# A change to a kernel

A Trainium2 kernel in Tile for eight cores. Each change is traced through the code before it is run; then its result is given, and at the end why.

## The inputs

From the reference program:

~~~python
kernel_name = 'mk_conv_preact_d2_conv_nhwc256_9b78ad'
~~~

The reference program's inputs, by name, type and shape, before any split over the cores:

~~~text
x: bfloat16 [32, 32, 64, 256]
L0_conv_z: bfloat16 [32, 256, 16]
L0_conv_W1: bfloat16 [16, 128]
L0_conv_b1: bfloat16 [128]
L0_conv_g1: bfloat16 [128]
L0_conv_be1: bfloat16 [128]
L0_conv_W2: bfloat16 [128, 12288]
L0_conv_b2: bfloat16 [12288]
L0_conv_Wb1: bfloat16 [16, 128]
L0_conv_bb1: bfloat16 [128]
L0_conv_gb1: bfloat16 [128]
L0_conv_beb1: bfloat16 [128]
L0_conv_Wb2: bfloat16 [128, 64]
L0_conv_bb2: bfloat16 [64]
L1_conv_z: bfloat16 [32, 256, 16]
L1_conv_W1: bfloat16 [16, 128]
L1_conv_b1: bfloat16 [128]
L1_conv_g1: bfloat16 [128]
L1_conv_be1: bfloat16 [128]
L1_conv_W2: bfloat16 [128, 12288]
L1_conv_b2: bfloat16 [12288]
L1_conv_Wb1: bfloat16 [16, 128]
L1_conv_bb1: bfloat16 [128]
L1_conv_gb1: bfloat16 [128]
L1_conv_beb1: bfloat16 [128]
L1_conv_Wb2: bfloat16 [128, 64]
L1_conv_bb2: bfloat16 [64]
~~~

## The kernel

This version passes the check below.

~~~python
from contextlib import ExitStack
from concourse import mybir
from concourse.libnrt import (PhysicalAddress, get_dma_mask_from_physical,
                              logical_to_physical_core_id)
from concourse.masks import make_identity
BF = mybir.dt.bfloat16
F32 = mybir.dt.float32
AF = mybir.ActivationFunctionType
ALU = mybir.AluOpType
AX = mybir.AxisListType
GROUPS = [list(range(8))]
EPS = 1e-5
NAMES = ("z", "W1", "b1", "g1", "be1", "W2", "b2", "Wb1", "bb1", "gb1", "beb1", "Wb2", "bb2")
def input_shard_spec():
    ax = ("core_a", "core_b", "hbm")
    return {"x": (None, ax, None, None),
            "L0_conv_z": (ax, None, None), "L1_conv_z": (ax, None, None)}
def kernel(tc, ins, outs):
    nc = tc.nc
    Kernel(tc, nc, ins, outs[0]).build()
class Kernel:
    def __init__(self, tc, nc, ins, out):
        self.tc, self.nc, self.ins, self.out = tc, nc, ins, out
    def use(self, eng, ns):
        self.load[eng] += ns
    def pick(self, act_ns, dve_ns):
        if self.only:
            return self.only
        e = "A" if self.load["A"] + act_ns <= self.load["D"] + dve_ns else "D"
        self.load[e] += act_ns if e == "A" else dve_ns
        return e
    def build(self):
        tc, nc = self.tc, self.nc
        self.load, self.only = {"A": 0.0, "D": 0.0}, None
        self.pid = nc.sync.partition_id()
        with ExitStack() as st:
            E = st.enter_context
            self.cp = E(tc.sbuf_pool(name="cp", bufs=1))
            self.wp = E(tc.sbuf_pool(name="wp", bufs=2))
            self.xtp = E(tc.sbuf_pool(name="xtp", bufs=2))
            self.xnp = E(tc.sbuf_pool(name="xnp", bufs=4))
            self.w2s = E(tc.sbuf_pool(name="w2s", bufs=2))
            self.w2pp = E(tc.sbuf_pool(name="w2pp", bufs=1))
            self.pp1 = E(tc.sbuf_pool(name="pp1", bufs=1))
            self.sp = E(tc.sbuf_pool(name="sp", bufs=2))
            self.pw = E(tc.psum_pool(name="pw", bufs=6))
            self.pc = E(tc.psum_pool(name="pc", bufs=1))
            self.img = [[nc.dram_tensor(f"img{b}{h}", [7, 32, 32, 256], BF, kind="Internal") for h in range(2)]
                        for b in range(2)]
            self.rows = [nc.dram_tensor(f"rows{i}", [32, 64, 256], BF, kind="Internal") for i in range(2)]
            self.btmp = [nc.dram_tensor(f"btmp{i}", [2, 4, 4, 32, 64], BF, kind="Internal") for i in range(2)]
            self.body()
    def body(self):
        tc, nc, cp = self.tc, self.nc, self.cp
        self.w2, self.par, self.wt, self.xT = {}, {}, {}, {}
        self.scale, self.nbias = {}, {}
        par0 = self.params(0)
        next(par0)
        self.idb = cp.tile([128, 128], BF, name="idb")
        make_identity(nc, self.idb[:])
        self.idf = cp.tile([128, 128], F32, name="idf")
        nc.gpsimd.tensor_copy(self.idf[:], self.idb[:])
        self.sel = cp.tile([128, 16, 128], BF, name="sel")
        for r in range(2):
            p0 = 64 * r
            for b in range(4):
                nc.gpsimd.tensor_copy(
                    self.sel[p0:p0 + 64, 4 * b:4 * b + 4].rearrange("p k (c s) -> p k c s", c=4),
                    self.idb[p0:p0 + 64, p0 + 16 * b:p0 + 16 * b + 16].rearrange("p (c k o) -> p k c o", c=4, o=1)
                    .broadcast_to([64, 4, 4, 32]))
        self.eps = cp.tile([128, 1], F32, name="eps")
        nc.vector.memset(self.eps[:], EPS)
        warm = self.sp.tile([128, 1], F32, name="warm")
        nc.scalar.activation(warm[:], self.eps[:], AF.Sqrt)
        nat = self.wp.tile([128, 64, 192], BF, name="w")
        w2 = self.ins["L0_conv_W2"][:, :].rearrange("h (i s) -> h i s", i=64)
        for k in range(2):
            nc.sync.dma_start(out=nat[:, 32 * k:32 * k + 32, :], in_=w2[:, 32 * k:32 * k + 32, :])
        list(par0)
        self.x = []
        xin = self.ins["x"]
        for b in range(4):
            t = cp.tile([128, 64, 64], BF, name=f"x{b}")
            self.x.append(t)
            for c in range(4):
                nc.sync.dma_start(out=t[32 * c:32 * c + 32], in_=xin[:, b, :, 64 * c:64 * c + 64])
        for q in range(4):
            self.w2[0, q] = self.w2pp.tile([128, 48, 64], BF, name=f"w2p{q}")
        def permute(q, h, e):
            self.copy(e, self.w2[0, q][:, :, 32 * h:32 * h + 32],
                      nat[:, 32 * h:32 * h + 32, 48 * q:48 * q + 48].rearrange("h i s -> h s i"))
        self.stats = cp.tile([128, 8, 4, 6], F32, name="st")
        h0 = list(self.hidden(0))
        g0, g1, xs = list(self.wgen(0)), list(self.wgen(1)), list(self.x_stats())
        E = mybir.EngineType
        with tc.manual_schedule(engines={E.PE, E.Activation, E.DVE}):
            self.mix(h0[:7])
            permute(0, 0, "A")
            permute(0, 1, "D")
            permute(1, 0, "A")
            for q in range(1, 4):
                permute(q, 1, "D")
            permute(2, 0, "A")
            permute(3, 0, "D")
            self.only = "A"
            self.mix(g0[:6])
            self.mix(h0[7:9])
            self.mix(g0[6:14], xs[:8])
            self.mix(h0[9:])
            self.mix(g0[14:], xs[8:])
            self.norm_pre(0)
            self.mix(g1[:4])
            self.only = None
            self.load = {"A": 0.0, "D": 0.0}
            self.norm_post(0)
            self.mix(self.make_xT(0, 0, True))
        list(self.params(1))
        h1 = list(self.hidden(1))
        for l in range(2):
            n = 4 * l
            last = l == 1
            if last:
                self.own(0)
                self.send(0)
                self.mix(g1, self.make_xT(l, 1))
                self.mix(self.conv(5, True), self.make_xT(l, 2))
                self.own(1)
                self.send(1)
                self.mix(self.wgen(6))
                self.mix(self.wgen(7), self.conv(6), self.make_xT(l, 3))
                self.own(2)
                land = self.wp.tile([128, 3, 2, 4096], BF, name="w")
                self.relay(land, [(2, 0), (2, 1), (2, 2)])
                self.mix(self.conv(7, True))
                land2 = self.wp.tile([128, 3, 2, 4096], BF, name="w")
                self.relay(land2, [(2, 3), (3, 0), (3, 1)], 3)
                self.relay(land, [(3, 2), (3, 3)])
            else:
                self.mix(self.conv(n), self.make_xT(l, 1), g1[4:])
                self.mix(self.wgen(2), self.conv(1), self.make_xT(l, 2), h1)
                self.mix(self.with_w2(self.wgen(3)), self.conv(2), self.make_xT(l, 3))
                g4 = list(self.wgen(4))
                self.mix(g4[:40], self.conv(3))
                g1 = list(self.wgen(5))
                with tc.manual_schedule(engines={E.PE, E.Activation, E.DVE}):
                    self.norm_pre(1)
                    self.only = "A"
                    self.mix(g4[40:44])
                    self.only = None
                    self.norm_post(1)
                    x1 = list(self.make_xT(1, 0, True))
                    x1[0]()
                    self.mix(g4[44:46])
                    self.mix(x1[1:])
                    self.mix(g4[46:])
                    self.mix(self.conv(4, True))
    def mix(self, *gens):
        items = [list(g) for g in gens]
        n = [len(i) for i in items]
        pos = [0] * len(items)
        while any(p < m for p, m in zip(pos, n)):
            k = min((j for j in range(len(items)) if pos[j] < n[j]), key=lambda j: (pos[j] + 0.5) / n[j])
            items[k][pos[k]]()
            pos[k] += 1
    def with_w2(self, gen):
        items = list(gen)
        per = len(items) // 4
        self.w2_load_next(0)
        self.w2_load_next(1)
        for i, f in enumerate(items):
            yield f
            if (i + 1) % per == 0:
                yield (lambda q=(i + 1) // per - 1: self.w2_next(q))
    def w2_load_next(self, q):
        w2 = self.ins["L1_conv_W2"][:, :].rearrange("h (i s) -> h i s", i=64)
        t = self.w2s.tile([128, 64, 48], BF, name="w2s")
        self.nc.sync.dma_start(out=t[:], in_=w2[:, :, 48 * q:48 * q + 48])
        self.w2["nat", q] = t
    def w2_next(self, q):
        t = self.w2["nat", q]
        self.w2[1, q] = self.w2pp.tile([128, 48, 64], BF, name=f"w2p{q}")
        self.nc.gpsimd.tensor_copy(self.w2[1, q][:], t[:].rearrange("h i s -> h s i"))
        if q < 2:
            self.w2_load_next(q + 2)
    def copy(self, eng, out, in_):
        nc = self.nc
        if eng == "A":
            nc.scalar.activation(out, in_, AF.Copy)
        elif eng == "D":
            nc.vector.tensor_copy(out, in_)
        else:
            nc.gpsimd.tensor_copy(out, in_)
    def params(self, l):
        nc, cp, p1 = self.nc, self.cp, self.pp1
        g = lambda n: self.ins[f"L{l}_conv_{n}"]
        q = nc.scalar if l == 0 else nc.sync
        z = p1.tile([128, 8, 17], BF, name=f"z{l}")
        w1 = p1.tile([17, 256], BF, name=f"w1{l}")
        gb = p1.tile([128, 4], BF, name=f"gb{l}")
        gf = p1.tile([128, 4], F32, name=f"gf{l}")
        b2 = p1.tile([128, 192], BF, name="b2")
        b2r = cp.tile([128, 3, 64], BF, name=f"b2r{l}")
        wb2 = p1.tile([128, 64], BF, name=f"wb2{l}")
        bb2 = p1.tile([128, 64], BF, name=f"bb2{l}")
        nc.vector.memset(z[:, :, 16:17], 1.0)
        self.par[l] = dict(z=z, w1=w1, gf=gf, gb=gb)
        row = lambda n: g(n)[:].rearrange("(o n) -> o n", o=1)
        col = lambda n: g(n)[:].rearrange("(n o) -> n o", o=1)
        nc.sync.dma_start(out=z[:, :, 0:16], in_=g("z")[:, :, :].rearrange("b l a -> (b l) a").rearrange("(p k) a -> p k a", p=128))
        q.dma_start(out=w1[0:16, 0:128], in_=g("W1")[:, :])
        q.dma_start(out=w1[16:17, 0:128], in_=row("b1"))
        q.dma_start(out=gb[:, 0:1], in_=col("g1"))
        q.dma_start(out=gb[:, 1:2], in_=col("be1"))
        nc.sync.dma_start(out=w1[0:16, 128:256], in_=g("Wb1")[:, :])
        nc.sync.dma_start(out=w1[16:17, 128:256], in_=row("bb1"))
        nc.sync.dma_start(out=gb[:, 2:3], in_=col("gb1"))
        nc.sync.dma_start(out=gb[:, 3:4], in_=col("beb1"))
        yield
        for r in range(2):
            nc.gpsimd.dma_start(out=b2[64 * r:64 * r + 64], in_=g("b2")[:].rearrange("(i s) -> i s", i=64))
        nc.gpsimd.dma_start(out=wb2[:], in_=g("Wb2")[:, :])
        nc.gpsimd.dma_start(out=bb2[:], in_=row("bb2").broadcast_to([128, 64]))
        for k in range(3):
            nc.gpsimd.tensor_copy(b2r[:, 2 - k, :], b2[:, k:192:3])
        self.par[l].update(b2r=b2r, wb2=wb2, bb2=bb2)
    def hidden(self, l):
        nc, cp, sp, p1 = self.nc, self.cp, self.sp, self.pp1
        P = self.par[l]
        zT = self.w2s.tile([17, 8, 128], BF, name="w2s")
        hT = [cp.tile([128, 128, 8], BF, name=f"hT{l}"), self.w2s.tile([128, 128, 8], BF, name="w2s")]
        P["hT"] = hT[0][:].rearrange("p n k -> p (n k)").rearrange("p (b c t) -> p b c t", b=4, c=4)
        hb = hT[1][:].rearrange("p n k -> p (n k)").rearrange("p (m n) -> p m n", m=8)
        held = {}
        def trans():
            pz = self.pw.tile([128, 8, 128], BF, name="pw")
            for k in range(8):
                nc.tensor.transpose(pz[0:17, k, :], P["z"][:, k, :], self.idb[:])
            nc.vector.tensor_copy(zT[:], pz[0:17])
        def first(j, e):
            ph = self.pw.tile([128, 4, 128], F32, name="pw")
            mv = sp.tile([128, 4, 2], F32, name="mv")
            rstd = sp.tile([128, 4], F32, name="rstd")
            s6 = sp.tile([128, 4, 6], F32, name="s6")
            for k in range(4):
                nc.tensor.matmul(ph[:, k, :], zT[:, 4 * e + k, :], P["w1"][:, 128 * j:128 * j + 128], start=True, stop=True)
            for k in range(4):
                nc.vector.bn_stats(s6[:, k, :], ph[:, k, :])
            for k in range(4):
                nc.vector.bn_aggr(mv[:, k, :], s6[:, k, :])
            nc.scalar.activation(rstd[:], mv[:, :, 1], AF.Sqrt, bias=self.eps[:])
            held[j, e] = ph, mv, rstd
            self.use("D", 1100)
        def second(j, e):
            ph, mv, rstd = held[j, e]
            if e == 0:
                nc.vector.tensor_copy(P["gf"][:, 2 * j:2 * j + 2], P["gb"][:, 2 * j:2 * j + 2])
            nc.vector.reciprocal(rstd[:], rstd[:])
            hn = sp.tile([128, 4, 128], BF, name="hn")
            pt = self.pw.tile([128, 4, 128], BF, name="pw")
            for k in range(4):
                nc.vector.tensor_scalar(hn[:, k, :], ph[:, k, :], mv[:, k, 0:1], rstd[:, k:k + 1], ALU.subtract, ALU.mult)
                nc.tensor.transpose(pt[:, k, :], hn[:, k, :], self.idb[:])
            nc.scalar.activation(hT[j][:, :, 4 * e:4 * e + 4].rearrange("p n k -> p k n"), pt[:], AF.Relu,
                                 scale=P["gf"][:, 2 * j:2 * j + 1], bias=P["gf"][:, 2 * j + 1:2 * j + 2])
            self.use("D", 1700)
            self.use("A", 660)
        def bias():
            pb = self.pw.tile([128, 512], F32, name="pw")
            for kk in range(8):
                nc.tensor.matmul(pb[:, 64 * kk:64 * kk + 64], hb[:, kk, :], P["wb2"][:], start=True, stop=True)
            bs = self.w2s.tile([128, 8, 64], BF, name="w2s")
            nc.vector.tensor_tensor(bs[:], pb[:].rearrange("p (k o) -> p k o", k=8),
                                    P["bb2"][:].rearrange("p (k o) -> p k o", k=1).broadcast_to([128, 8, 64]), ALU.add)
            for ch in range(2):
                for r in range(2):
                    p0 = 64 * ch + 32 * r
                    for b in range(4):
                        nc.sync.dma_start(out=self.btmp[l][r, b, ch::2].rearrange("c p o -> p c o"),
                                          in_=bs[p0:p0 + 32, 2 * b:2 * b + 2, :])
            bm = cp.tile([128, 512], BF, name=f"bm{l}")
            nc.sync.dma_start(out=bm[:], in_=self.btmp[l][:, :, :, :, :].rearrange("r b c p o -> (r b c p o)")
                              .rearrange("(n f) -> n f", f=512))
            P["bm"] = bm
        yield trans
        for j in range(2):
            for e in range(2):
                yield (lambda j=j, e=e: first(j, e))
            for e in range(2):
                yield (lambda j=j, e=e: second(j, e))
        yield bias
    def wgen(self, n):
        nc = self.nc
        l, b = divmod(n, 4)
        P = self.par[l]
        def group(o0, k):
            if o0 == 0 and k == 0:
                self.wt[n] = self.wp.tile([128, 128, 3, 64], BF, name="w")
            ps = self.pw.tile([128, 4, 128], F32, name="pw")
            wq = self.w2[l, o0 // 16]
            for s in range(4):
                sl = 3 * (o0 % 16 + s) + k
                for r in range(2):
                    nc.tensor.matmul(ps[64 * r:64 * r + 64, s, :], wq[:, sl, :],
                                     P["hT"][:, b, :, 32 * r:32 * r + 32],
                                     start=True, stop=True, skip_group_check=True)
            self.copy(self.pick(478, 602), self.wt[n][:, :, k, o0:o0 + 4].rearrange("p q o -> p o q"), ps[:])
        for o0 in range(0, 64, 4):
            for k in range(3):
                yield (lambda o0=o0, k=k: group(o0, k))
    def conv(self, n, alone=False):
        nc = self.nc
        l, b = divmod(n, 4)
        P = self.par[l]
        st = {}
        def taps(j):
            return max(j - 1, 0), min(j + 1, 7)
        def shared(blk):
            xT = self.xT[l, b]
            if alone and blk % 2:
                ps = st[blk] = [self.pw.tile([128, 512], F32, name="pw") for r in range(2)]
            else:
                ps = st[blk] = [self.pc.tile([128, 512], F32, name=f"pc{r}") for r in range(2)]
            b2 = P["b2r"][:].rearrange("p k o -> p (k o)")
            for r in range(2):
                p0 = 64 * r
                nc.tensor.matmul(ps[r][:], self.sel[p0:p0 + 64, 4 * b + blk, :], P["bm"][p0:p0 + 64, :], start=True, stop=False,
                                 tile_position=(p0, 0), skip_group_check=True)
            for j in range(-1, 9):
                lo, hi = taps(j)
                k0 = 1 - j + lo
                for r in range(2):
                    p0 = 64 * r
                    nc.tensor.matmul(ps[r][:, 64 * lo:64 * hi + 64], xT[p0:p0 + 64, 8 * blk + j + 1, :],
                                     b2[p0:p0 + 64, 64 * k0:64 * (k0 + hi - lo + 1)], start=False, stop=False,
                                     tile_position=(p0, 0), skip_group_check=True)
        def own(blk, part):
            xT = self.xT[l, b]
            ps = st[blk]
            wv = self.wt[n][:].rearrange("p q k o -> p (q k o)")
            q0 = 8 * blk
            for j in (range(-1, 4), range(4, 9))[part]:
                lo, hi = taps(j)
                m = hi - lo + 1
                for c in range(4):
                    for r in range(2):
                        p0 = 64 * r
                        if not 0 <= 64 * c + 32 * r + q0 + j < 256:
                            continue
                        off = (32 * c + q0 + lo) * 192 + (j - lo + 1) * 64
                        if off + 128 * m <= 24576:
                            rhs = wv[p0:p0 + 64, off:off + 128 * m].rearrange("p (m o) -> p m o", m=m)[:, :, 0:64]
                        else:
                            rhs = wv[p0:p0 + 64, off - 64:off - 64 + 128 * m].rearrange("p (m o) -> p m o", m=m)[:, :, 64:128]
                        nc.tensor.matmul(ps[r][32 * c:32 * c + 32, 64 * lo:64 * hi + 64],
                                         xT[p0:p0 + 64, q0 + j + 1, 32 * c:32 * c + 32], rhs, start=False, stop=False,
                                         tile_position=(p0, 32 * c), skip_group_check=True)
            if part == 1:
                for r in range(2):
                    t0 = 32 * r + q0
                    xs = self.x[b][:, :, t0:t0 + 8]
                    nc.vector.tensor_tensor(xs, ps[r][:].rearrange("p (v o) -> p o v", v=8), xs, ALU.add)
                    self.use("D", 602)
                if l == 0:
                    for r in range(2):
                        t0 = 32 * r + q0
                        nc.vector.bn_stats(self.stats[:, t0 // 8, b, :], self.x[b][:, :, t0:t0 + 8])
                        self.use("D", 602)
        for blk in range(4):
            yield (lambda blk=blk: (shared(blk), own(blk, 0)))
            yield (lambda blk=blk: own(blk, 1))
    def x_stats(self):
        def one(b, g):
            self.nc.vector.bn_stats(self.stats[:, g, b, :], self.x[b][:, :, 8 * g:8 * g + 8])
            self.use("D", 602)
        for b in range(4):
            for g in range(8):
                yield (lambda b=b, g=g: one(b, g))
    def norm_pre(self, l):
        tc, nc, cp, sp = self.tc, self.nc, self.cp, self.sp
        mv = sp.tile([128, 8, 2], F32, name="gmv")
        for g in range(8):
            nc.vector.bn_aggr(mv[:, g, :], self.stats[:, g].rearrange("p b s -> p (b s)"))
        sm = sp.tile([128, 16], F32, name="gsm")
        nc.vector.tensor_tensor(sm[:, 8:16], mv[:, :, 0], mv[:, :, 0], ALU.mult)
        nc.vector.tensor_tensor(sm[:, 8:16], sm[:, 8:16], mv[:, :, 1], ALU.add)
        nc.vector.tensor_copy(sm[:, 0:8], mv[:, :, 0])
        pt = self.pw.tile([128, 512], F32, name="pw")
        nc.tensor.transpose(pt[0:16, 0:128], sm[:], self.idf[:])
        mine = cp.tile([16, 4], F32, name=f"mine{l}")
        nc.vector.tensor_reduce(mine[:], pt[0:16, 0:128].rearrange("p (c s) -> p c s", c=4), AX.X, ALU.add)
        self.every = cp.tile([16, 8, 4], F32, name=f"every{l}")
        with tc.collective(replica_groups=GROUPS, shared_outs=[self.every[:]], sems=1) as cc:
            (recv,) = cc.sems
            cc.remote_dma_broadcast_einops(self.every[:], mine[:], remote_sem=recv, repeat="R p f -> S p R f")
            cc.wait_inc(recv, 16, acquire=[self.every[:]])
    def norm_post(self, l):
        nc, cp, sp = self.nc, self.cp, self.sp
        red = sp.tile([16, 4], F32, name="gred")
        nc.vector.tensor_reduce(red[:], self.every[:].rearrange("p r c -> p c r"), AX.X, ALU.add)
        rx = self.pp1.tile([16, 4, 32], F32, name="grx")
        nc.vector.tensor_copy(rx[:], red[:].rearrange("p (c o) -> p c o", o=1).broadcast_to([16, 4, 32]))
        pa = self.pw.tile([128, 512], F32, name="pw")
        nc.tensor.matmul(pa[:, 0:16], rx[:].rearrange("p c s -> p (c s)"), self.idf[0:16, 0:16], start=True, stop=True)
        s = sp.tile([128, 16], F32, name="gs")
        nc.vector.tensor_scalar(s[:], pa[:, 0:16], 1.0 / 256, None, ALU.mult)
        v = sp.tile([128, 8], F32, name="gv")
        nc.vector.tensor_tensor(v[:], s[:, 0:8], s[:, 0:8], ALU.mult)
        nc.vector.tensor_tensor(v[:], s[:, 8:16], v[:], ALU.subtract)
        nc.vector.tensor_scalar(v[:], v[:], 0.0, None, ALU.max)
        sc = cp.tile([128, 8], F32, name=f"gsc{l}")
        nb = cp.tile([128, 8], F32, name=f"gnb{l}")
        nc.scalar.activation(sc[:], v[:], AF.Sqrt, bias=self.eps[:])
        nc.vector.reciprocal(sc[:], sc[:])
        nc.vector.scalar_tensor_tensor(nb[:], s[:, 0:8], -1.0, sc[:], ALU.mult, ALU.mult)
        self.scale[l], self.nbias[l] = sc, nb
    def make_xT(self, l, b, fast=False):
        nc = self.nc
        sc, nb = self.scale[l], self.nbias[l]
        def halo(xn, t, dst):
            xT = self.xT[l, b]
            ph = self.pw.tile([128, 128], BF, name="pw")
            for r in range(2):
                nc.tensor.transpose(ph[64 * r:64 * r + 64, :], xn[:, t, 1 - r, :], self.idb[:])
            if dst == 0:
                nc.vector.tensor_copy(xT[0:64, 0, 32:128], ph[0:64, 0:96])
                nc.vector.tensor_copy(xT[64:128, 0, :], ph[64:128, :])
                nc.vector.memset(xT[0:64, 0, 0:32], 0.0)
            else:
                nc.vector.tensor_copy(xT[64:128, 33, 0:96], ph[64:128, 32:128])
                nc.vector.tensor_copy(xT[0:64, 33, :], ph[0:64, :])
                nc.vector.memset(xT[64:128, 33, 96:128], 0.0)
        held = {}
        def scaled(tg):
            if tg == 0:
                self.xT[l, b] = self.xtp.tile([128, 34, 128], BF, name="xT")
            xn = held[tg] = self.xnp.tile([128, 8, 2, 64], BF, name="xn")
            for r in range(2):
                g = 4 * r + tg
                src = self.x[b][:, :, 8 * g:8 * g + 8].rearrange("p i t -> p t i")
                e = "DADADADD"[2 * tg + r] if fast else "D"
                self.use(e, 456 if e == "D" else 710)
                if e == "A":
                    nc.scalar.activation(xn[:, :, r, :], src, AF.Identity, bias=nb[:, g:g + 1], scale=sc[:, g:g + 1])
                else:
                    nc.vector.tensor_scalar(xn[:, :, r, :], src, sc[:, g:g + 1], nb[:, g:g + 1], ALU.mult, ALU.add)
        def turned(tg):
            xn = held[tg]
            pt = self.pw.tile([128, 8, 128], BF, name="pw")
            for t in range(8):
                nc.tensor.transpose(pt[:, t, :], xn[:, t].rearrange("p r i -> p (r i)"), self.idb[:])
            self.copy("ADAA"[tg] if fast else self.pick(904, 602), self.xT[l, b][:, 1 + 8 * tg:9 + 8 * tg, :], pt[:])
        if fast:
            yield (lambda: [scaled(tg) for tg in range(4)])
            yield (lambda: [turned(tg) for tg in range(4)])
            yield (lambda: halo(held[3], 7, 0))
            yield (lambda: halo(held[0], 0, 33))
        else:
            for tg in range(4):
                yield (lambda tg=tg: scaled(tg))
                yield (lambda tg=tg: (turned(tg), halo(held[0], 0, 33) if tg == 0 else halo(held[3], 7, 0) if tg == 3 else None))
    def routes(self, cc):
        for arm in self.tc.SwitchCoreId([mybir.EngineType.Pool], n=128):
            rank = arm.logical % 8
            base = arm.logical - rank
            dst = logical_to_physical_core_id(base, arm.node_id_4, trn_type="TRN2")
            pa = PhysicalAddress.from_phys(dst, node_id=arm.node_id_4)
            to = dict(remote_sem=cc.sems[0], pid=pa.pnc, routing_id=pa.rid,
                      dma_engine_mask=get_dma_mask_from_physical(int(arm) % 128, dst))
            incs = 0
            for k in range(1, 8):
                src = logical_to_physical_core_id(base + k, arm.node_id_4, trn_type="TRN2")
                incs += bin(get_dma_mask_from_physical(src, dst)).count("1")
            yield rank, to, incs
    def own(self, b):
        with self.tc.If(self.pid == 0) as first:
            for c in range(4):
                self.nc.sync.dma_start(out=self.out[:, b, :, 64 * c:64 * c + 64], in_=self.x[b][32 * c:32 * c + 32])
        if b < 2:
            return
        with first.Else():
            for c in range(4):
                self.nc.sync.dma_start(out=self.rows[b - 2][:, :, 64 * c:64 * c + 64], in_=self.x[b][32 * c:32 * c + 32])
    def send(self, b):
        tc, nc = self.tc, self.nc
        img = self.img[b]
        with tc.collective(replica_groups=GROUPS, shared_outs=[i[:, :, :, :] for i in img], sems=2, stream=f"img{b}") as cc:
            for rank, to, incs in self.routes(cc):
                if rank == 0:
                    cc.wait_entry_barrier(synchronizes=[])
                for h in range(2):
                    to["remote_sem"] = cc.sems[h]
                    for c in range(4 if rank else 0):
                        cc.remote_dma(img[h][rank - 1, :, :, 64 * c:64 * c + 64],
                                      self.x[b][32 * c:32 * c + 32, 32 * h:32 * h + 32, :], **to)
                    if rank == 0:
                        cc.wait_inc(cc.sems[h], 4 * incs, acquire=[img[h][:, :, :, :]])
        for h in range(2):
            with tc.If(self.pid == 0):
                for k in range(1, 8):
                    nc.sync.dma_start(out=self.out[:, 4 * k + b, 32 * h:32 * h + 32, :], in_=img[h][k - 1])
    def relay(self, land, parts, own=None):
        tc, nc = self.tc, self.nc
        if own is not None:
            self.own(own)
        with tc.collective(replica_groups=GROUPS, shared_outs=[land[:, k] for k in range(len(parts))], sems=len(parts),
                           stream="land", alternate_barrier_sems=True) as cc:
            for rank, to, incs in self.routes(cc):
                p0 = 32 * (rank % 4)
                if rank == 0:
                    cc.wait_entry_barrier(synchronizes=[])
                for k, (b, q) in enumerate(parts):
                    to["remote_sem"] = cc.sems[k]
                    if rank:
                        cc.remote_dma(land[p0:p0 + 32, k, rank // 4, :],
                                      self.rows[b - 2][:, 16 * q:16 * q + 16, :].rearrange("s o l -> s (o l)"), **to)
                    else:
                        cc.wait_inc(cc.sems[k], incs, acquire=[land[:, k]])
        for k, (b, q) in enumerate(parts):
            with tc.If(self.pid == 0):
                for r in range(1, 8):
                    p0 = 32 * (r % 4)
                    nc.sync.dma_start(out=self.out[:, 4 * r + b, 16 * q:16 * q + 16, :].rearrange("s o l -> s (o l)"),
                                      in_=land[p0:p0 + 32, k, r // 4, :])
~~~

## The check

Each version is built for the chip and then run in the instruction-level simulator with its race detector on. The run must end, and the outputs must be finite and agree with the reference within bounds. A version can fail by a data race, a semaphore race, a deadlock, NaN or inf, wrong values, a read of memory that it has not written, or a refusal by the build. The simulator fills memory that was never written with NaN and refuses most reads of bytes that still belong to an earlier tile. Tile gives a tile its slot at its first write; tiles of one tag take their slots in the order in which the code first writes them, while other ready work may be reordered; a deadlock over slots is found when the kernel is built. The race detector takes semaphore waits and drains, with what follows from them, as order. Queue order serves between TensorE's matmuls and transposes, except in the row-tile case below; on another engine it does not order a compute instruction's write after an earlier compute instruction's read, whatever the distance. It also counts as data races, when nothing orders them, two engines on one PSUM bank and 32-partition quadrant, reads included; two matmuls from different row tiles of one tiling mode into one bank and quadrant; and two Pool instructions in which different Q7 cores both read or both write the same 16 partitions, the cores being counted from each operand's start partition. A wait on an engine's compute instruction covers its earlier compute instructions. Most reads of SBUF or PSUM bytes last written under another tensor's name are refused, padding included.

## Change 1, to the kernel above

~~~diff
--- before.py
+++ after.py
@@ -45,9 +45,6 @@
             self.sp = E(tc.sbuf_pool(name="sp", bufs=2))
             self.pw = E(tc.psum_pool(name="pw", bufs=6))
             self.pc = E(tc.psum_pool(name="pc", bufs=1))
-            self.img = [[nc.dram_tensor(f"img{b}{h}", [7, 32, 32, 256], BF, kind="Internal") for h in range(2)]
-                        for b in range(2)]
-            self.rows = [nc.dram_tensor(f"rows{i}", [32, 64, 256], BF, kind="Internal") for i in range(2)]
             self.btmp = [nc.dram_tensor(f"btmp{i}", [2, 4, 4, 32, 64], BF, kind="Internal") for i in range(2)]
             self.body()
     def body(self):
@@ -120,21 +117,18 @@
             n = 4 * l
             last = l == 1
             if last:
-                self.own(0)
-                self.send(0)
+                self.relay(0)
                 self.mix(g1, self.make_xT(l, 1))
-                self.mix(self.conv(5, True), self.make_xT(l, 2))
-                self.own(1)
-                self.send(1)
-                self.mix(self.wgen(6))
-                self.mix(self.wgen(7), self.conv(6), self.make_xT(l, 3))
-                self.own(2)
-                land = self.wp.tile([128, 3, 2, 4096], BF, name="w")
-                self.relay(land, [(2, 0), (2, 1), (2, 2)])
+                self.mix(self.conv(5, True))
+                self.relay(1)
+                self.mix(self.wgen(6), self.make_xT(l, 2))
+                self.open_w(7)
+                self.open_xT(l, 3)
+                self.mix(self.conv(6, True))
+                self.relay(2)
+                self.mix(self.wgen(7), self.make_xT(l, 3))
                 self.mix(self.conv(7, True))
-                land2 = self.wp.tile([128, 3, 2, 4096], BF, name="w")
-                self.relay(land2, [(2, 3), (3, 0), (3, 1)], 3)
-                self.relay(land, [(3, 2), (3, 3)])
+                self.relay(3)
             else:
                 self.mix(self.conv(n), self.make_xT(l, 1), g1[4:])
                 self.mix(self.wgen(2), self.conv(1), self.make_xT(l, 2), h1)
@@ -288,13 +282,17 @@
             for e in range(2):
                 yield (lambda j=j, e=e: second(j, e))
         yield bias
+    def open_w(self, n):
+        self.wt[n] = self.wp.tile([128, 128, 3, 64], BF, name="w")
+    def open_xT(self, l, b):
+        self.xT[l, b] = self.xtp.tile([128, 34, 128], BF, name="xT")
     def wgen(self, n):
         nc = self.nc
         l, b = divmod(n, 4)
         P = self.par[l]
         def group(o0, k):
-            if o0 == 0 and k == 0:
-                self.wt[n] = self.wp.tile([128, 128, 3, 64], BF, name="w")
+            if n not in self.wt:
+                self.open_w(n)
             ps = self.pw.tile([128, 4, 128], F32, name="pw")
             wq = self.w2[l, o0 // 16]
             for s in range(4):
@@ -431,8 +429,8 @@
                 nc.vector.memset(xT[64:128, 33, 96:128], 0.0)
         held = {}
         def scaled(tg):
-            if tg == 0:
-                self.xT[l, b] = self.xtp.tile([128, 34, 128], BF, name="xT")
+            if (l, b) not in self.xT:
+                self.open_xT(l, b)
             xn = held[tg] = self.xnp.tile([128, 8, 2, 64], BF, name="xn")
             for r in range(2):
                 g = 4 * r + tg
@@ -464,60 +462,41 @@
             base = arm.logical - rank
             dst = logical_to_physical_core_id(base, arm.node_id_4, trn_type="TRN2")
             pa = PhysicalAddress.from_phys(dst, node_id=arm.node_id_4)
-            to = dict(remote_sem=cc.sems[0], pid=pa.pnc, routing_id=pa.rid,
-                      dma_engine_mask=get_dma_mask_from_physical(int(arm) % 128, dst))
-            incs = 0
+            to = dict(pid=pa.pnc, routing_id=pa.rid, dma_engine_mask=get_dma_mask_from_physical(int(arm) % 128, dst))
+            incs = [0]
             for k in range(1, 8):
                 src = logical_to_physical_core_id(base + k, arm.node_id_4, trn_type="TRN2")
-                incs += bin(get_dma_mask_from_physical(src, dst)).count("1")
+                incs.append(bin(get_dma_mask_from_physical(src, dst)).count("1"))
             yield rank, to, incs
-    def own(self, b):
-        with self.tc.If(self.pid == 0) as first:
-            for c in range(4):
-                self.nc.sync.dma_start(out=self.out[:, b, :, 64 * c:64 * c + 64], in_=self.x[b][32 * c:32 * c + 32])
-        if b < 2:
-            return
-        with first.Else():
-            for c in range(4):
-                self.nc.sync.dma_start(out=self.rows[b - 2][:, :, 64 * c:64 * c + 64], in_=self.x[b][32 * c:32 * c + 32])
-    def send(self, b):
+    def relay(self, b):
         tc, nc = self.tc, self.nc
-        img = self.img[b]
-        with tc.collective(replica_groups=GROUPS, shared_outs=[i[:, :, :, :] for i in img], sems=2, stream=f"img{b}") as cc:
+        lw = self.wp.tile([128, 6, 4096], BF, name="w")
+        lx = self.xtp.tile([128, 34, 128], BF, name="xT")
+        cols = [lw[:, c] for c in range(6)] + [lx[:].rearrange("p a b -> p (a b)")[:, 0:4096]]
+        with tc.collective(replica_groups=GROUPS, shared_outs=cols, sems=7, stream="land", alternate_barrier_sems=True) as cc:
             for rank, to, incs in self.routes(cc):
                 if rank == 0:
                     cc.wait_entry_barrier(synchronizes=[])
-                for h in range(2):
-                    to["remote_sem"] = cc.sems[h]
-                    for c in range(4 if rank else 0):
-                        cc.remote_dma(img[h][rank - 1, :, :, 64 * c:64 * c + 64],
-                                      self.x[b][32 * c:32 * c + 32, 32 * h:32 * h + 32, :], **to)
+                for c in range(7):
+                    due = 0
+                    for g in range(4):
+                        q, r = divmod(4 * c + g, 7)
+                        r += 1
+                        due += 4 * incs[r]
+                        if rank == r:
+                            dst = cols[c][32 * g:32 * g + 32].rearrange("p (o l) -> p o l", o=16)
+                            for w in range(4):
+                                cc.remote_dma(dst[:, :, 64 * w:64 * w + 64],
+                                              self.x[b][32 * w:32 * w + 32, 16 * q:16 * q + 16, :],
+                                              remote_sem=cc.sems[c], **to)
                     if rank == 0:
-                        cc.wait_inc(cc.sems[h], 4 * incs, acquire=[img[h][:, :, :, :]])
-        for h in range(2):
+                        cc.wait_inc(cc.sems[c], due, acquire=[cols[c]])
+        with tc.If(self.pid == 0):
+            for c in range(4):
+                nc.sync.dma_start(out=self.out[:, b, :, 64 * c:64 * c + 64], in_=self.x[b][32 * c:32 * c + 32])
+        for c in range(7):
             with tc.If(self.pid == 0):
-                for k in range(1, 8):
-                    nc.sync.dma_start(out=self.out[:, 4 * k + b, 32 * h:32 * h + 32, :], in_=img[h][k - 1])
-    def relay(self, land, parts, own=None):
-        tc, nc = self.tc, self.nc
-        if own is not None:
-            self.own(own)
-        with tc.collective(replica_groups=GROUPS, shared_outs=[land[:, k] for k in range(len(parts))], sems=len(parts),
-                           stream="land", alternate_barrier_sems=True) as cc:
-            for rank, to, incs in self.routes(cc):
-                p0 = 32 * (rank % 4)
-                if rank == 0:
-                    cc.wait_entry_barrier(synchronizes=[])
-                for k, (b, q) in enumerate(parts):
-                    to["remote_sem"] = cc.sems[k]
-                    if rank:
-                        cc.remote_dma(land[p0:p0 + 32, k, rank // 4, :],
-                                      self.rows[b - 2][:, 16 * q:16 * q + 16, :].rearrange("s o l -> s (o l)"), **to)
-                    else:
-                        cc.wait_inc(cc.sems[k], incs, acquire=[land[:, k]])
-        for k, (b, q) in enumerate(parts):
-            with tc.If(self.pid == 0):
-                for r in range(1, 8):
-                    p0 = 32 * (r % 4)
-                    nc.sync.dma_start(out=self.out[:, 4 * r + b, 16 * q:16 * q + 16, :].rearrange("s o l -> s (o l)"),
-                                      in_=land[p0:p0 + 32, k, r // 4, :])
+                for g in range(4):
+                    q, r = divmod(4 * c + g, 7)
+                    nc.sync.dma_start(out=self.out[:, 4 * (r + 1) + b, 16 * q:16 * q + 16, :].rearrange("s o l -> s (o l)"),
+                                      in_=cols[c][32 * g:32 * g + 32])
~~~

### Trace

1. The hunks in order.
   - `build` drops the DRAM tensors `img` and `rows`; `btmp` stays.
   - The `last` branch replaces `own`/`send`/old `relay` by `relay(0)` to `relay(3)`, moves `make_xT(l, 2)` and `make_xT(l, 3)` later, runs `conv(6, True)`, and calls `open_w(7)` and `open_xT(l, 3)` early.
   - `open_w` and `open_xT` are new, and `wgen` and `scaled` open a tile only if its key is absent (tags "w" and "xT", two slots each).
   - `routes` drops `remote_sem` from `to` and makes `incs` a list.
   - The new `relay(b)` takes one "w" tile and one "xT" tile as seven landing columns with seven semaphores, sends SBUF to SBUF, and writes `out` on core 0.

2. Leftover names. Do any readers of `img`, `rows`, `own` or `send` remain? All were in removed methods or in the removed part of the branch. The `own` inside `conv` is a local function. `to` now has no `remote_sem`, and each call gives `remote_sem=cc.sems[c], **to`, so no keyword appears twice. Closed.

3. Space. `lw` is 6 × 4096 × 2 = 49152 bytes; `wt` is 128 × 3 × 64 × 2 = 49152. `lx` has the shape of `xT`, 34 × 128 × 2 = 8704. No tag grows.

4. Piece map, with i = 4c + g.
   - c=0 gives i=0..3: q=0, ranks 1 to 4.
   - c=1 gives i=4..7: q=0 ranks 5, 6, 7, then q=1 rank 1.
   - c=3 gives i=12..15: q=1 ranks 6 and 7, then q=2 ranks 1 and 2.
   - c=6 gives i=24..27: q=3 ranks 4 to 7.

   The 28 pieces are 7 ranks × 4 quarters, each once. The sender does `r += 1` before comparing, while the output loop keeps the remainder and writes `4 * (r + 1) + b`. Piece 7 is rank 1, quarter 1 in both, so it lands in image 4 + b at rows 16 to 31. The map agrees.

5. Layout. `x[b]` holds partition 32w+s, row o, column l, loaded from `xin[:, b, :, 64 * c:64 * c + 64]`. A destination of [32, 4096] is viewed as [32, 16, 256], and `dst[:, :, 64 * w:64 * w + 64]` takes [32, 16, 64]. Shapes match, and four w fill all 256 columns. The output `s o l -> s (o l)` is contiguous over 16 × 256 = 4096. Partitions are stepped through dim 0 alone on both SBUF sides, as the Trainium skill's DMA page demands. Values are right.

6. Unwritten bytes. `lx` has 4352 elements per partition, and only 0:4096 are landed. Are the last 256 read? `cols[6]` is cut to `[:, 0:4096]` and every output of a landed piece reads `cols[c]`, so no. Each column gets four groups of 32 partitions, all 128. A later `xT` tile in that slot is written afresh: rows 1 to 32 by `turned`, and rows 0 and 33 by `halo` with its memsets.

7. Semaphore counts. The removed code waited `4 * incs` for four sends from each of seven sources, so each send adds the popcount of its source's mask. The new `due` adds `4 * incs[r]` for each of four pieces, and each piece is four sends on `cc.sems[c]`. `incs = [0]` followed by seven appends puts source k at index k. With at most 16 engines, `due` is at most 256, below the old bound of 4 × 7 × 16 = 448. Counts meet exactly.

8. Could increments of relay b+1 reach `cc.sems[c]` while rank 0 still waits in relay b? Rank 0 waits on all seven columns inside relay b, and runs `cc.wait_entry_barrier` in every relay. Every rank 1 to 7 has 16 sends per relay, so none skips the exchange. The barrier semaphores alternate: relays 0 and 2 share one set, 1 and 3 the other. A core reaching relay 2's barrier has passed relay 1's, which each peer signals after relay 0. The barrier's internals are not printed; the removed code already ran three collectives in sequence on this stream with the same option. Nothing printed opens a semaphore race.

9. Source data. Is `x[b]` final at its send? `conv(4)` ends inside the manual block before `relay(0)`; `conv(5, True)`, `conv(6, True)` and `conv(7, True)` each precede their relay. The last write is `tensor_tensor(xs, ...)` in `own(blk, 1)`; afterwards the sends and the output DMAs only read. The statistics were consumed in `norm_pre(1)`. Closed.

10. "w" slots, by first write: wt4, lw0, wt5, lw1, wt6, lw2, wt7, lw3. `open_w(7)` makes wt7's tile before lw2, but the first write of wt7 comes in `wgen(7)`, after `relay(2)`. Does this close a cycle? lw2 can take lw1's slot after its output DMAs, or wt6's after `conv(6)`; both precede `relay(2)`. wt7 then takes the remaining slot, whose last user is also earlier. lw3 needs lw2 or wt7 released, after `relay(2)` or `conv(7)`. Every need points backwards. Even if wt7 took a slot at `open_w`, lw1's slot would serve, leaving wt6's to lw2 after `conv(6)`.

11. "xT" slots: xT(1,0), lx0, xT(1,1), lx1, xT(1,2), lx2, xT(1,3), lx3. Of the "w" and "xT" tiles `conv(6)` reads only xT(1,2) and wt6, and halos come from the same image's `xn`. xT(1,3) needs xT(1,2) after `conv(6)`, or lx1 or lx2 after its outputs. Moving `make_xT(l, 2)` after `relay(1)` is what puts xT(1,2) behind lx1. Again every need points backwards.

12. Cross-core cycle? Core 0's Pool blocks until all ranks send x[b]. A sender needs its own conv b+4 and core 0's readiness, which needs core 0's slots. Work on PE, ACT and DVE after relay b never feeds that same relay, and the changed branch puts no compute on Pool. No cycle.

13. PSUM. `conv(6, True)` takes two "pw" banks for odd blocks and "pc" for even ones, one bank for each r, so row tiles stay in separate banks. "pw" has six; this conv runs with nothing mixed in, and its banks are released by the DVE add. `wgen(6)` with `make_xT(l, 2)` takes banks that are each evacuated in the same step.

14. Remote writes and reuse. Landing columns are disjoint in bytes, within a column by 32-partition group and by 64-element column strip. Core 0's reads follow `acquire=[cols[c]]`; later tiles in those slots wait for the output DMAs through Tile's tracking. Each send has 32 × 16 = 512 runs of 128 bytes, 16 sends per rank, against 8 sends of 1024 before: descriptor load is unchanged. The core-0 copy of `x[b]` into image b and the 28 pieces write disjoint parts of `out`, and cover all 32 images over four relays.

15. Weighing. No fault was met in counts, layout, slot order or lifetimes. The riskiest new access is the landing in `lx`, an "xT" slot just read by matmuls; it closes on `shared_outs=cols` with the entry barrier, and on `acquire=[cols[c]]` for the reads. The remaining doubt is the builder's handling of seven semaphores on one stream, which no printed line refuses. The forecast is a pass.

Verdict before the run: it passes the check (chance of passing: 82 in 100).

### Result

The version was refused by the build.

~~~text
AssertionError: expected contiguous dims after the partition dim: ap=[[24576, 32], [256, 16], [1, 64]]
~~~

## Trying a fix

The build wants every dimension after the partition one to be contiguous and prints `ap=[[24576, 32], [256, 16], [1, 64]]`. The step 24576 is 6 × 4096, the row of `lw`, so this is the landing side in `relay`: `dst` views 4096 elements as 16 rows of 256, and `dst[:, :, 64 * w:64 * w + 64]` takes 64 of each 256. The source slice of `x[b]` steps 64 over runs of 64 and is contiguous. The change's strided `dst` set the fault off; `lx` columns have the same slip. A repair that keeps the four sends into these tiles must give each one run of 16 × 64 = 1024 elements per partition. Landing strip `w` at `1024 * w` does so in both tiles. The interleaving then belongs to the output copies, local DMAs that may stride in DRAM.

~~~diff
--- before.py
+++ after.py
@@ -485,8 +485,7 @@
                         due += 4 * incs[r]
                         if rank == r:
-                            dst = cols[c][32 * g:32 * g + 32].rearrange("p (o l) -> p o l", o=16)
                             for w in range(4):
-                                cc.remote_dma(dst[:, :, 64 * w:64 * w + 64],
-                                              self.x[b][32 * w:32 * w + 32, 16 * q:16 * q + 16, :],
+                                cc.remote_dma(cols[c][32 * g:32 * g + 32, 1024 * w:1024 * w + 1024],
+                                              self.x[b][32 * w:32 * w + 32, 16 * q:16 * q + 16, :].rearrange("p o l -> p (o l)"),
                                               remote_sem=cc.sems[c], **to)
                     if rank == 0:
@@ -499,4 +498,6 @@
                 for g in range(4):
                     q, r = divmod(4 * c + g, 7)
-                    nc.sync.dma_start(out=self.out[:, 4 * (r + 1) + b, 16 * q:16 * q + 16, :].rearrange("s o l -> s (o l)"),
-                                      in_=cols[c][32 * g:32 * g + 32])
+                    for w in range(4):
+                        nc.sync.dma_start(out=self.out[:, 4 * (r + 1) + b, 16 * q:16 * q + 16, 64 * w:64 * w + 64],
+                                          in_=cols[c][32 * g:32 * g + 32, 1024 * w:1024 * w + 1024]
+                                          .rearrange("p (o l) -> p o l", o=16))
~~~

Both sides of each send become 32 partitions by 1024 contiguous elements, in `lw` and `lx` alike. Four sends per piece remain, so `due` is unchanged, and tile sizes stay. The output copies keep strip, row and column in order, with four copies per piece. The refusal hid everything after it: slot order, seven semaphores reused by four relays on stream "land", and their ordering across cores remain untested, which is the larger risk. Chance of passing: 70 in 100.

The patched version passed the check.

The run confirms that flat landing strips of 1024 elements and the slots pass the build, and that counts and values then pass the simulator; it was not run on a chip. The patch cures the fault for the check and keeps the direct sends, four per piece. It gives up whole-row output copies: each relay has 112 copies with runs of 64 elements in `out`, in place of 28 with runs of 4096. Both hunks were tested together.

## Why change 1 failed

The rule that decides the case is the builder's own: an SBUF destination of `remote_dma` must be contiguous after its partition dim. It comes from the refusal, and no printed line of the kernel states it. The SBUF sources printed here are all contiguous, so the run does not test the rule on a source. Before the change, 64-wide strips were sent only into the DRAM tensor `img`, from contiguous slices of `x[b]`, and `land[p0:p0 + 32, k, rank // 4, :]` received whole rows.

On a chip. The build refuses this version, so no program exists and nothing reaches a chip.

The trace in hindsight. Step 5 stopped short. What it checked is true: the shapes match, four w fill all 256 columns, and partitions step through dim 0 alone. It then closed the access on the unstated assumption that `remote_dma` takes any free-dim pattern in SBUF. Step 14 even counted 512 runs of 128 bytes per send, and passed on to descriptor load. Its claim that this load is unchanged holds for images 0 and 1 alone: the removed `relay` moved images 2 and 3 in four sends per rank and image, each of 32 runs of 4096 elements. The removed lines were a warning, though the rule itself was not printed.

Step 15 named the landing in `lx` as riskiest, but looked only at slot and ordering. Its doubt about seven semaphores on one stream did not come true: the patched version keeps them and passes.

Steps 8 and 12 also rest on a false premise: `wait_inc` here executes nothing and does not block core 0's Pool. It declares a count, and later accesses to `acquire=[cols[c]]` wait for it. The counts of step 7 hold, and the patched version leaves `due` as it was.

To carry over. Wherever a `remote_dma` lands in an SBUF tile, write out the SBUF access pattern and check that the dims after the partition dim are contiguous. A strip of each row that was accepted in DRAM can be refused there.
